# A change to a kernel

A Trainium2 kernel in raw Bass. Each change is traced through the code before it is run; then its result is given, and at the end why.

## The inputs

From the reference program:

~~~python
kernel_name = 'mk_xattn_ffn_d1_seqx_r8_2a81ad'
~~~

The reference program's inputs, by name, type and shape:

~~~text
x: float32 [128, 64, 128]
ctx_1024: float32 [128, 64, 128]
L0_xattn_Wq: float32 [128, 128]
L0_xattn_bq: float32 [128]
L0_xattn_Wk: float32 [128, 128]
L0_xattn_bk: float32 [128]
L0_xattn_Wv: float32 [128, 128]
L0_xattn_bv: float32 [128]
L0_ffn_W_router: float32 [8, 128]
L0_ffn_b_router: float32 [8]
L0_ffn_experts_inter: float32 [8, 128, 512]
L0_ffn_experts_out: float32 [8, 512, 128]
~~~

## The kernel

This version passes the check below. Parts that the changes do not touch are left out, as marked.

~~~python
import concourse.bass as bass
from concourse import mybir
from contextlib import ExitStack
F32 = mybir.dt.float32
F32R = mybir.dt.float32r
BF16 = mybir.dt.bfloat16
I32 = mybir.dt.int32
U32 = mybir.dt.uint32
ALU = mybir.AluOpType
ACT = mybir.ActivationFunctionType
AX = mybir.AxisListType
P = 128
BATCHES, SEQ, D = 128, 64, 128
HEADS, HD = 16, 8
EXPERTS, INNER, TOP_K = 8, 512, 2
TOKENS = BATCHES * SEQ
CAPACITY = -(-TOKENS * 5 // (EXPERTS * 4))
TILES = TOKENS // P
G = 4
CHUNKS = TILES // G
TOK = G * P
SLOTS = EXPERTS * CAPACITY
SLOT_TILES = CAPACITY // P
ROW_GATE, ROW_TOKEN, ROW = D, D + EXPERTS, D + EXPERTS + 8
PARTS = ROW // 16
NO_SLOT = 16384
LN_EPS, L2_EPS = 1e-5, 1e-12
RING = 6
ROWS_RING = 8
PLACES_RING = 4
IT = INNER // P
UNITS = [(0, 1), (1, 1)] + [(c, 2) for c in range(2, CHUNKS, 2)]
LAST = len(UNITS) - 1
DUO = 2 * G
PAIR = 2
GROUPS = SLOT_TILES // PAIR
ALL_GROUPS = EXPERTS * GROUPS
PG = PAIR * P
STEPS = range(-1, CHUNKS + 3)
def valid(chunk):
    return 0 <= chunk < CHUNKS
def after(engine, sem, number):
    if number >= 0:
        engine.wait_ge(sem, number + 1)
def unit_of(chunk):
    return chunk if chunk < 2 else chunk // 2 + 1
def scatters(u):
    return UNITS[u][1] * G * TOP_K
def may_be_full(u):
    return UNITS[u][0] * TOK * TOP_K >= SLOTS
def first_half(s):
    return next((u for u, (first, number) in enumerate(UNITS) if first + number + 1 == s), None)
def second_half(s):
    return first_half(s - 1)
def tiles(u):
    first, number = UNITS[u]
    return slice(first % 2 * G, first % 2 * G + number * G)
class Local:
    def __init__(self, engine, sem):
        self.engine, self.sem, self.count, self.named = engine, sem, 0, {}
    def add(self, instruction, name=None):
        instruction.then_inc(self.sem, 1)
        self.count += 1
        self.named[name] = self.count
    def wait(self, name=None):
        self.engine.wait_ge(self.sem, self.named[name] if name else self.count)
def build(nc, x, ctx_t, wq_t, bq, wkv_t, bkv, wr_t, br, w_in, w_out, out, slots):
    with ExitStack() as stack:
        def sb(name, shape, dt=F32):
            return stack.enter_context(nc.sbuf_tensor(name, shape, dt))
        def sem(name):
            return stack.enter_context(nc.semaphore(name))
# ... lines 73 to 87 left out
        before = sb("before", [P, P], BF16)
        ones = sb("ones", [P, P], BF16)
        iota8 = sb("iota8", [P, EXPERTS])
        slot_no = sb("slot_no", [P, SLOT_TILES])
        token_no = sb("token_no", [P, TILES], I32)
        zeros = sb("zeros", [P, D])
        x_sb = sb("x_sb", [P, RING, G, D])
        ct_sb = sb("ct_sb", [P, RING, TOK])
        rows = sb("rows", [P, ROWS_RING, G, ROW])
        xn = sb("xn", [P, 2, G, D])
        xnt = sb("xnt", [P, TOK])
        qt = sb("qt", [P, 2, TOK])
        kvb = sb("kvb", [P, 2, G, 2, D])
        sq = sb("sq", [P, G, 2, D])
# ... lines 102 to 104 left out
        state = sb("state", [P, 2, G, D])
        x1t = sb("x1t", [P, TOK])
        sums = sb("sums", [P, 2, 2, G, 6])
        mean_var = sb("mean_var", [P, 2, 2, G, 2])
# ... lines 109 to 124 left out
        earlier = sb("earlier", [P, 2, EXPERTS], BF16)
# ... lines 126 to 129 left out
        fewest = sb("fewest", [1, LAST + 1], I32)
# ... lines 131 to 139 left out
        filled = sb("filled", [P, EXPERTS, SLOT_TILES], U32)
# ... lines 141 to 147 left out
        ps0, ps1, ps2, ps3 = [stack.enter_context(nc.psum_tensor(f"ps{i}", [P, 1024], F32)) for i in range(4)]
        ps_kv = ps0[:, :].rearrange("p (g a d) -> p g a d", g=G, a=2)
        ps_state = ps1[:, :].rearrange("p (h g d) -> p h g d", h=2, g=G)
        ps_t, ps_q = ps2[:, 0:512], ps2[:, 512:1024]
        ps_o = ps3[:, 0:512].rearrange("p (g d) -> p g d", g=G)
        ps_logit = ps3[:, 512:512 + DUO * EXPERTS].rearrange("p (g e) -> p g e", g=DUO)
        ps_rank = ps3[:, 768:768 + DUO * EXPERTS].rearrange("p (g e) -> p g e", g=DUO)
        ps_last = ps3[:, 896:896 + EXPERTS]
        ps_count = ps3[:, 912:912 + EXPERTS]
        HALF = IT * PG // 2
        def output_at(i):
            return 0 if i == 1 else i - 2 if i > 2 else -1
        def turned(t):
            e, g = t // GROUPS, t % GROUPS
            u = e * (GROUPS + 1) + g + (g >= 2)
            return ps2[:, 512 * (u % 2):512 * (u % 2) + PG]
        def centred(e):
            return (ps0, ps1, ps2)[min(e, 2)][:, 0:INNER]
# ... lines 166 to 172 left out
        rows_sent = [sem(f"rows_sent{u}") for u in range(LAST + 1)]
# ... lines 174 to 176 left out
        kv_projected, q_projected, qt_made = map(sem, ("kv_projected", "q_projected", "qt_made"))
# ... lines 178 to 182 left out
        x1_turned, x1t_made, logits_ready = map(sem, ("x1_turned", "x1t_made", "logits_ready"))
        var_ready, std_ready, scales_ready = map(sem, ("var_ready", "std_ready", "scales_ready"))
        shift_ready, exp_ready, routed_ready, earlier_ready, rank_ready, rank_taken, place_ready = map(
            sem, ("shift_ready", "exp_ready", "routed_ready", "earlier_ready", "rank_ready", "rank_taken", "place_ready"))
        last_summed, last_counted, all_summed, slots_ready = map(
            sem, ("last_summed", "last_counted", "all_summed", "slots_ready"))
        pads_cleared = sem("pads_cleared")
        dve_order = sem("dve_order")
# ... lines 191 to 205 left out
        def norms_of(s):
            return slice(0 if valid(s + 1) else 1, 2 if valid(s - 2) else 1)
        block = stack.enter_context(nc.Block())
        @block.sync
        def _(sp):
            def load(u):
                first, number = UNITS[u]
                last, b = first + number - 1, first % RING
                if last >= RING:
                    after(sp, x1_made, last - RING)
                    after(sp, kv_projected, last - RING)
                if u > 0:
                    sp.dma_start(x_sb[:, b:b + number], x_q[first // 2][:, first % 2:first % 2 + number]) \
                        .then_inc(x_loaded[u], 16)
                sp.dma_start(ct_sb[:, b:b + number, :], ctx_t[:, first * TOK:(first + number) * TOK]
                             .rearrange("d (k t) -> d k t", k=number)).then_inc(ct_loaded[u], 16)
            def store(u):
                if u is None:
                    return
                first, number = UNITS[u]
                b = first % ROWS_RING
                after(sp, place_ready, u)
                sp.dma_start(out_q[first // 2][:, first % 2:first % 2 + number], rows[:, b:b + number]) \
                    .then_inc(x1_stored[u], 16)
            def load_weights(e):
                par = e % 2
                sp.dma_start(wi_sb[:, par, :], w_in[e]).then_inc(weights_loaded[par], 16)
                sp.dma_start(wo_sb[:, par, :].rearrange("p (t h) -> p t h", t=IT),
                             w_out[e].rearrange("p (t h) -> p t h", t=IT)).then_inc(weights_loaded[par], 16)
            def load_slots(e):
                par = e % 2
                sp.dma_start(xg[:, par, 0:PAIR, :], slots_e[e][:, 0:PAIR, :]).then_inc(xg_begun[par], 16)
                sp.dma_start(xg[:, par, PAIR:SLOT_TILES, :], slots_e[e][:, PAIR:SLOT_TILES, :]) \
                    .then_inc(xg_loaded[par], 16)
            sp.dma_start(bkv_sb[:, :], bkv.rearrange("(a d) -> a d", a=1).broadcast_to([P, 2 * D])) \
                .then_inc(bias_loaded, 16)
            sp.dma_start(wkv_sb[:, :], wkv_t).then_inc(kv_consts_loaded, 16)
            load(0)
            sp.dma_start(br_sb[:, :], br.rearrange("(a d) -> a d", a=1).broadcast_to([P, EXPERTS])) \
                .then_inc(small_loaded, 16)
            for s in STEPS:
                for u in range(1, LAST + 1):
                    if s == max(-1, UNITS[u][0] - 3):
                        load(u)
                store(second_half(s - 1))
                if s == 2:
                    sp.wait_ge(pads_cleared, 1)
                    sp.dma_start(out[TOKENS:TOKENS + P, 0:D], zeros[:, :]).then_inc(dummies_stored, 16)
                    for e in range(2):
                        load_weights(e)
            sp.wait_ge(slots_ready, 1)
            load_slots(0)
            store(LAST)
            sp.wait_ge(xg_loaded[0], 16)
            load_slots(1)
            for e in range(2, EXPERTS):
                sp.wait_ge(weights_low, 2 * (e - 2) + 2)
                load_weights(e)
                after(sp, group_turned, (e - 2) * GROUPS + GROUPS - 1)
                after(sp, gates_made, e - 2)
                sp.wait_ge(rows_added[e % 2], 16 * SLOT_TILES * (e // 2))
                load_slots(e)
        @block.gpsimd
        def _(pool):
            order = Local(pool, pool_order)
            pool.memset(ones[:, :], 1.0).then_inc(ones_made, 1)
            order.add(pool.memset(ident[:, :], 0.0))
            order.add(pool.memset(centre[:, :], -1.0 / D))
# ... lines 274 to 289 left out
            pool.iota(iota8[:, :], pattern=[[1, EXPERTS]], base=0, channel_multiplier=0,
                      allow_small_or_imprecise_dtypes=True)
            pool.iota(slot_no[:, :], pattern=[[1, SLOT_TILES]], base=0, channel_multiplier=SLOT_TILES,
                      allow_small_or_imprecise_dtypes=True)
            pool.iota(token_no[:, :], pattern=[[DUO * P * PARTS, TILES // DUO], [PARTS, DUO]], base=0,
                      channel_multiplier=DUO * PARTS)
            pool.iota(token[:, :, :], pattern=[[0, EXPERTS], [0, SLOT_TILES]], base=TOKENS * PARTS,
                      channel_multiplier=PARTS)
            pool.memset(zeros[:, :], 0.0)
            pool.memset(rows[:, :, :, ROW_TOKEN + 1:ROW], 0.0)
            pool.drain().then_inc(pads_cleared, 1)
            def keep_pace(u, pair):
                c = sum(UNITS[u]) + 1
                if pair == 1 and valid(c):
                    after(pool, x1_made, c)
                if pair == 2 and valid(c + 2):
                    after(pool, q_projected, c + 2)
                if pair == 3 and valid(c + 3):
                    after(pool, kv_projected, c + 3)
                if pair == 4 and valid(c + 1):
                    after(pool, attended, c + 1)
                if pair == 5 and valid(c + 2):
                    after(pool, state_summed, c + 2)
                if pair == 6:
                    if valid(c + 3):
                        after(pool, q_projected, c + 3)
                    elif valid(c + 1):
                        after(pool, x1_made, c + 1)
                if pair == 7:
                    if valid(c + 4):
                        after(pool, kv_projected, c + 4)
                    elif valid(c + 2):
                        after(pool, x1_made, c + 2)
            def scatter(u):
                first, number = UNITS[u]
                for j in range(scatters(u)):
                    c = first + j // (G * TOP_K)
                    if j % 2 == 0:
                        keep_pace(u, j // 2)
                    pool.indirect_dma_start(
                        slots[:, :], bass.IndirectOffsetOnAxis(ap=place_no[:, u % PLACES_RING, j:j + 1], axis=0),
                        rows[:, c % ROWS_RING, j // TOP_K % G, :], None, bounds_check=SLOTS - 1, oob_is_err=False,
                    ).then_inc(rows_sent[u], 16)
            for u in range(LAST + 1):
                if not may_be_full(u):
                    after(pool, place_ready, u)
                    scatter(u)
                elif u < LAST:
                    after(pool, place_ready, u)
                    least = pool.value_load(fewest[0:1, u:u + 1])
                    with pool.If(least < CAPACITY):
                        scatter(u)
                        pool.wait_ge(rows_sent[u], 16 * scatters(u))
                else:
                    for w in range(LAST + 1):
                        if not may_be_full(w):
                            pool.wait_ge(rows_sent[w], 16 * scatters(w))
                    pool.wait_ge(last_counted, 1)
                    least = pool.value_load(fewest[0:1, u:u + 1])
                    with pool.If(least < CAPACITY):
                        after(pool, place_ready, u)
                        scatter(u)
                        pool.wait_ge(rows_sent[u], 16 * scatters(u))
                        pool.sem_inc(slots_ready, 1)
                    with pool.Else():
                        pool.sem_inc(slots_ready, 1)
            for u in range(LAST + 1):
                pool.wait_ge(x1_stored[u], 16)
            pool.wait_ge(dummies_stored, 16)
            for e in range(EXPERTS):
                after(pool, gates_made, e)
                if e > 0:
                    pool.wait_ge(rows_added[(e - 1) % 2], 16 * SLOT_TILES * ((e - 1) // 2 + 1))
                for j in range(SLOT_TILES):
                    if j % PAIR == 0:
                        after(pool, y_made, e * GROUPS + j // PAIR)
# ... lines 366 to 370 left out
            for b in range(2):
                pool.wait_ge(rows_added[b], 16 * SLOT_TILES * (EXPERTS // 2))
        @block.scalar
        def _(act):
# ... lines 375 to 380 left out
            def roots(s):
                if valid(s + 1) or valid(s - 2):
                    after(act, var_ready, s + 1)
                    after(act, scales_ready, s)
                    act.activation(std[:, norms_of(s), :], mean_var[:, s % 2, norms_of(s), :, 1], ACT.Sqrt,
                                   bias=eps_sb[:, :]).then_inc(std_ready, 1)
            def norm1(n):
                after(act, scales_ready, n)
                after(act, x_turned, n - 2)
                for g in range(G):
                    ins = act.activation(xn[:, n % 2, g, :], x_sb[:, n % RING, g, :], ACT.Identity,
                                         scale=inv[:, (n - 1) % ROWS_RING, 0, g:g + 1], bias=shift[:, (n - 1) % 2, g:g + 1])
                ins.then_inc(x_normed, 1)
            def high_part(e, which):
                par = e % 2
                if which == 0:
                    after(act, wi_centred, e)
                    act.copy(wi_hi[:, par, :], centred(e)).then_inc(weights_high, 1)
                else:
                    act.wait_ge(weights_loaded[par], 32 * (e // 2 + 1))
                    act.copy(wo_hi[:, par, :], wo_sb[:, par, :]).then_inc(weights_high, 1)
            for s in STEPS:
# ... lines 403 to 431 left out
                if valid(s):
# ... lines 433 to 435 left out
                    after(act, attended, s - 2)
                    act.activation(qt[:, s % 2, :], ps_q, ACT.Identity, bias=bq_sb[:, :]).then_inc(qt_made, 1)
                if valid(n):
                    norm1(n)
# ... lines 440 to 450 left out
            for i in range(1, ALL_GROUPS + 2):
# ... lines 452 to 460 left out
                if 0 <= y:
                    e = y // GROUPS
                    if y % GROUPS == 0:
                        after(act, gates_made, e)
                        if e >= 2:
                            act.wait_ge(rows_added[e % 2], 16 * SLOT_TILES * (e // 2))
                    after(act, y_turned, y)
                    for q in range(PAIR):
# ... lines 469 to 473 left out
                if i < ALL_GROUPS:
                    after(act, up_done, i)
                    after(act, down_done, i - 2)
                    act.activation(hid_hi[:, i % 2, :], [ps0, ps1][i % 2][:, :], ACT.Relu).then_inc(hid_high, 1)
                if i < ALL_GROUPS and i % GROUPS < 2 and 1 < i // GROUPS + 1 < EXPERTS:
                    high_part(i // GROUPS + 1, i % GROUPS)
        @block.vector
        def _(dve):
            order = Local(dve, dve_order)
            order.add(dve.memset(earlier[:, 0, :], 0.0))
            def spread(scalars, t):
                return scalars.broadcast_to([P, t.stop - t.start, EXPERTS])
            def stats(n):
                dve.wait_ge(x_loaded[unit_of(n)], 16)
                for g in range(G):
                    ins = dve.bn_stats(sums[:, (n - 1) % 2, 0, g, :], x_sb[:, n % RING, g, :])
                order.add(ins, "sums 1")
            def means(s):
                order.wait("sums 1" if valid(s + 1) else "sums 2")
                for ln in range(2)[norms_of(s)]:
                    for g in range(G):
                        ins = dve.bn_aggr(mean_var[:, s % 2, ln, g, :], sums[:, s % 2, ln, g, :])
                ins.then_inc(var_ready, 1)
            def invert(s):
                after(dve, std_ready, s + 1)
                order.add(dve.reciprocal(inv[:, s % ROWS_RING, norms_of(s), :], std[:, norms_of(s), :]), "inverse")
            def shift_means(s):
                order.wait("inverse")
                if valid(s + 1):
                    dve.scalar_tensor_tensor(shift[:, s % 2, :], mean_var[:, s % 2, 0, :, 0], -1.0,
                                             inv[:, s % ROWS_RING, 0, :], ALU.mult, ALU.mult).then_inc(scales_ready, 1)
                else:
                    dve.sem_inc(scales_ready, 1)
            def sum_squares(s):
                after(dve, kv_squared, s)
                order.add(dve.tensor_reduce(ss[:, :, :, :], sq[:, :, :, :].rearrange("p g a (h i) -> p g a h i", i=HD),
                                            AX.X, ALU.add), "squares")
            def guard_norms(s):
                order.wait("squares")
                dve.tensor_scalar(ss[:, :, :, :], ss[:, :, :, :], L2_EPS * L2_EPS, None, ALU.max).then_inc(norms_ready, 1)
            def mask_state(a):
                after(dve, state_summed, a)
                after(dve, attended, a - 1)
                dve.tensor_tensor(state[:, :, :, :].rearrange("p h g d -> p (h g) d"),
                                  ps_state.rearrange("p h g d -> p (h g) d"),
                                  head_mask[:, None, :].broadcast_to([P, 2 * G, D]),
                                  ALU.mult).then_inc(state_made, 1)
            def norm_products(s):
                after(dve, kv_rooted, s)
                order.add(dve.tensor_tensor(key_scale[:, :, :], kv_norm[:, :, 0, :], kv_norm[:, :, 1, :], ALU.mult), "norms")
            def invert_norms(s):
                order.wait("norms")
                order.add(dve.reciprocal(key_scale[:, :, :], key_scale[:, :, :]), "key scale")
            def scale_keys(s):
                after(dve, kv_copied, s)
                order.wait("key scale")
                keys = kvb[:, s % 2, :, 0, :].rearrange("p g (h i) -> p g h i", i=HD)
                dve.tensor_tensor(keys, keys, key_scale[:, :, :, None].broadcast_to([P, G, HEADS, HD]),
                                  ALU.mult).then_inc(kn_made, 1)
            def residual(a):
                after(dve, attended, a)
                if a >= ROWS_RING:
                    w = unit_of(a - ROWS_RING)
                    dve.wait_ge(x1_stored[w], 16)
                    dve.wait_ge(rows_sent[w], 16 * scatters(w))
                dve.tensor_tensor(rows[:, a % ROWS_RING, :, 0:D], x_sb[:, a % RING], ps_o, ALU.add).then_inc(x1_made, 1)
            def stats2(a):
                after(dve, x1_made, a)
                for g in range(G):
                    ins = dve.bn_stats(sums[:, a % 2, 1, g, :], rows[:, a % ROWS_RING, g, 0:D])
                order.add(ins, "sums 2")
            def inverse2(u):
                first, number = UNITS[u]
                k = (first + 2) % ROWS_RING
                return inv[:, k:k + number, 1, :]
            def by_chunk(tile):
                return tile.rearrange("p (k g) e -> p k g e", g=G)
            def scale_logits(u, part):
                first, number = UNITS[u]
                if u == LAST:
                    first, number = first + part - 1, 1
                t = slice(first % 2 * G, first % 2 * G + number * G)
                k = (first + 2) % ROWS_RING
                after(dve, logits_ready, first + number - 1)
                order.add(dve.tensor_tensor(by_chunk(scaled[:, t, :]), by_chunk(ps_logit[:, t, :]),
                                            inv[:, k:k + number, 1, :, None].broadcast_to([P, number, G, EXPERTS]),
                                            ALU.mult), "scaled")
            def experts_of(t, signal):
                order.wait("scaled")
                order.add(dve.tensor_tensor(logit[:, t, :], scaled[:, t, :], spread(br_sb[:, None, :], t), ALU.add), "logits")
                order.wait("logits")
                for g in range(t.start, t.stop):
                    ins = dve.max(best[:, g, :], logit[:, g, :])
                order.add(ins, "best")
                order.wait("best")
                ins = dve.tensor_tensor(shifted[:, t, :], logit[:, t, :], spread(best[:, t, 0:1], t), ALU.subtract)
                if signal is not None:
                    ins.then_inc(signal, 1)
                for g in range(t.start, t.stop):
                    ins = dve.max_index(best_no[:, g, :], best[:, g, :], logit[:, g, :])
                order.add(ins, "best numbers")
            def choices_of(t):
                number = t.stop - t.start
                order.wait("best numbers")
                order.add(dve.tensor_tensor(
                    chosen[:, t, :, :], best_no[:, t, 0:TOP_K, None].broadcast_to([P, number, TOP_K, EXPERTS]),
                    iota8[:, None, None, :].broadcast_to([P, number, TOP_K, EXPERTS]), ALU.is_equal), "chosen")
                order.add(dve.tensor_scalar(first_slot[:, t, :], best_no[:, t, 0:TOP_K], float(CAPACITY), float(NO_SLOT),
                                            ALU.mult, ALU.add), "first slots")
                order.wait("chosen")
                order.add(dve.tensor_tensor(either[:, t, :], chosen[:, t, 0, :], chosen[:, t, 1, :], ALU.add), "either")
            def step(s):
                n, a, l = s + 1, s - 1, s - 2
                p1, p2 = first_half(s), second_half(s)
                if p1 is not None:
                    early, late = (slice(0, G), slice(G, DUO)) if p1 == LAST else (None, tiles(p1))
                if p2 is not None:
                    first, number = UNITS[p2]
                    t, k, columns = tiles(p2), first % ROWS_RING, number * G * TOP_K
                if s == CHUNKS + 1:
                    dve.wait_ge(last_summed, 1)
                    scale_logits(p1, 1)
                    dve.tensor_reduce(fewest[0:1, LAST:LAST + 1], ps_last[0:1, :], AX.X, ALU.min).then_inc(last_counted, 1)
                if valid(n):
                    stats(n)
                if p2 is not None:
                    after(dve, exp_ready, p2)
                    order.wait("either")
                    dve.scalar_tensor_tensor(routed[:, t, :], expo[:, t, :], 0.0, either[:, t, :], ALU.is_gt,
                                             ALU.mult).then_inc(routed_ready, 1)
                    order.add(dve.tensor_reduce(total[:, t], expo[:, t, :], AX.X, ALU.add), "total")
                if valid(n) or valid(l):
                    means(s)
                if p2 is not None:
                    after(dve, routed_ready, p2)
                    order.add(dve.tensor_reduce(in_chunk[:, :], routed[:, t, :].rearrange("p g e -> p e g"),
                                                AX.X, ALU.add), "in chunk")
                if valid(s):
                    sum_squares(s)
                if p2 is not None:
                    order.wait("in chunk")
                    dve.tensor_tensor(earlier[:, 1 - p2 % 2, :], earlier[:, p2 % 2, :], in_chunk[:, :],
                                      ALU.add).then_inc(earlier_ready, 1)
                    order.wait("total")
                    order.add(dve.reciprocal(total[:, t], total[:, t]), "inverse total")
                elif valid(n) or valid(l):
                    invert(s)
                if valid(s):
                    guard_norms(s)
                if p2 is not None:
                    after(dve, rank_ready, p2)
                    order.add(dve.scalar_tensor_tensor(fits[:, t, :], ps_rank[:, t, :], float(CAPACITY), routed[:, t, :],
                                                       ALU.is_lt, ALU.mult), "fits")
                    if may_be_full(p2) and p2 < LAST:
                        dve.tensor_reduce(fewest[0:1, p2:p2 + 1], ps_rank[0:1, t.start, :], AX.X, ALU.min)
                    if valid(n) or valid(l):
                        invert(s)
                    order.wait("fits")
                    dve.scalar_tensor_tensor(place[:, t, :], ps_rank[:, t, :], -float(NO_SLOT), fits[:, t, :], ALU.add,
                                             ALU.mult).then_inc(rank_taken, 1)
                if valid(n) or valid(l):
                    shift_means(s)
                if s == CHUNKS + 1:
                    experts_of(early, None)
                    choices_of(early)
                if p2 is not None:
                    order.wait("inverse total")
                    order.add(dve.tensor_tensor(coef[:, 0:number, :], total[:, t].rearrange("p (k g) -> p k g", g=G),
                                                inverse2(p2), ALU.mult), "coef")
                if valid(a):
                    mask_state(a)
                if p2 is not None:
                    after(dve, rank_taken, p2)
                    order.add(dve.tensor_tensor(
                        place_k[:, t, :, :], chosen[:, t, :, :],
                        place[:, t, None, :].broadcast_to([P, number * G, TOP_K, EXPERTS]), ALU.mult), "places by choice")
                if valid(s):
                    norm_products(s)
                if p2 is not None:
                    order.wait("coef")
                    dve.tensor_tensor(rows[:, k:k + number, :, ROW_GATE:ROW_TOKEN], by_chunk(expo[:, t, :]),
                                      coef[:, 0:number, :, None].broadcast_to([P, number, G, EXPERTS]), ALU.mult)
                    order.wait("places by choice")
                    order.add(dve.tensor_reduce(place_f[:, t, :], place_k[:, t, :, :], AX.X, ALU.add), "slots")
                if valid(s):
                    invert_norms(s)
                if p2 is not None:
                    dve.tensor_copy(rows[:, k:k + number, :, ROW_TOKEN].rearrange("p k g -> p (k g)").bitcast(I32),
                                    token_no[:, first * G:(first + number) * G])
                    order.wait("slots")
                    if p2 >= PLACES_RING:
                        dve.wait_ge(rows_sent[p2 - PLACES_RING], 16 * scatters(p2 - PLACES_RING))
                    dve.tensor_tensor(place_no[:, p2 % PLACES_RING, 0:columns],
                                      place_f[:, t, :].rearrange("p g k -> p (g k)"),
                                      first_slot[:, t, :].rearrange("p g k -> p (g k)"), ALU.add).then_inc(place_ready, 1)
                if valid(s):
                    scale_keys(s)
                if p1 is not None:
                    scale_logits(p1, 2)
                if valid(a):
                    residual(a)
                if p1 is not None:
                    experts_of(late, shift_ready)
                if valid(a):
                    stats2(a)
                if p1 is not None:
                    choices_of(late)
            def split_biases():
# ... lines 682 to 684 left out
                for r in range(3):
                    order.add(dve.tensor_copy(bkv_part[:, r, :], left[:, :]))
                    order.wait()
                    if r == 0:
                        order.add(dve.tensor_scalar(bkv_rows[:, :], bkv_part[:, r, :], ident[:, r:r + 1], None, ALU.mult))
                    else:
                        order.add(dve.scalar_tensor_tensor(bkv_rows[:, :], bkv_part[:, r, :], ident[:, r:r + 1],
                                                           bkv_rows[:, :], ALU.mult, ALU.add))
# ... lines 693 to 697 left out
                dve.sem_inc(bias_ready, 1)
            def low_part(e, which):
                par = e % 2
                after(dve, weights_high, 2 * e + which)
                if which == 0:
                    dve.tensor_tensor(wi_lo[:, par, :], centred(e), wi_hi[:, par, :].bitcast(F32),
                                      ALU.subtract).then_inc(weights_low, 1)
                else:
                    dve.tensor_tensor(wo_lo[:, par, :], wo_sb[:, par, :], wo_hi[:, par, :].bitcast(F32),
                                      ALU.subtract).then_inc(weights_low, 1)
            split_biases()
            for s in STEPS:
                if s == 0:
                    dve.wait_ge(small_loaded, 16 * 4)
                if s == 2:
                    dve.wait_ge(pads_cleared, 1)
                    dve.wait_ge(wr_turned, 1)
                    dve.tensor_copy(wr_mid[:, :], ps_logit[:, 0, :]).then_inc(wr_ready, 1)
                step(s)
            low_part(0, 0)
            dve.wait_ge(all_summed, 1)
            order.add(dve.tensor_tensor(filled[:, :, :], slot_no[:, None, :].broadcast_to([P, EXPERTS, SLOT_TILES]),
                                        ps_count[:, :, None].broadcast_to([P, EXPERTS, SLOT_TILES]), ALU.is_lt), "filled")
            def turned_low(t):
                after(dve, xgt_high, t)
                dve.tensor_tensor(xgt_lo[:, t % 2, :], turned(t),
                                  xgt_hi[:, t % 2, :].bitcast(F32), ALU.subtract).then_inc(xgt_low, 1)
            def gates_of(e):
                par = e % 2
                dve.wait_ge(xg_loaded[par], 16 * (e // 2 + 1))
                if e >= 2:
                    after(dve, y_made, (e - 2) * GROUPS + GROUPS - 1)
                dve.tensor_copy(gate[:, par, :], xg[:, par, :, ROW_GATE + e])
                if e == 0:
                    order.wait("filled")
                dve.copy_predicated(token[:, e, :], filled[:, e, :],
                                    xg[:, par, :, ROW_TOKEN].bitcast(I32)).then_inc(gates_made, 1)
            turned_low(0)
            low_part(0, 1)
            dve.wait_ge(high_half, 1)
            dve.scalar_tensor_tensor(hid_lo[:, 0, 0:HALF], ps0[:, 0:HALF], 0.0, hid_hi[:, 0, 0:HALF].bitcast(F32),
                                     ALU.max, ALU.subtract).then_inc(low_half, 1)
            after(dve, hid_high, 0)
            dve.scalar_tensor_tensor(hid_lo[:, 0, HALF:], ps0[:, HALF:], 0.0, hid_hi[:, 0, HALF:].bitcast(F32),
                                     ALU.max, ALU.subtract).then_inc(hid_low, 1)
            turned_low(1)
            low_part(1, 0)
            gates_of(0)
            low_part(1, 1)
            for i in range(1, ALL_GROUPS):
                t = i + 1
                if t < ALL_GROUPS:
                    turned_low(t)
                    if t % GROUPS == 1:
                        gates_of(t // GROUPS)
                after(dve, hid_high, i)
                after(dve, down_done, i - 2)
                dve.scalar_tensor_tensor(hid_lo[:, i % 2, :], [ps0, ps1][i % 2][:, :], 0.0,
                                         hid_hi[:, i % 2, :].bitcast(F32), ALU.max,
                                         ALU.subtract).then_inc(hid_low, 1)
                if i % GROUPS < 2 and 1 < i // GROUPS + 1 < EXPERTS:
                    low_part(i // GROUPS + 1, i % GROUPS)
        @block.tensor
        def _(pe):
            def idle_products(number):
                for _ in range(number):
                    pe.matmul(ps1[:, INNER:INNER + P], ones[:, :], ones[:, :], start=True, stop=True)
            pe.wait_ge(ones_made, 1)
            idle_products(24)
            pe.wait_ge(consts_made, 2)
            def centre_wi(e):
                pe.wait_ge(weights_loaded[e % 2], 32 * (e // 2 + 1))
                pe.matmul(centred(e), centre[:, :], wi_sb[:, e % 2, :], start=True, stop=True).then_inc(wi_centred, 1)
            for s in STEPS:
                n, a, l = s + 1, s - 1, s - 2
                u = second_half(s)
                if valid(a):
                    after(pe, kn_made, a)
                    after(pe, state_made, a - 1)
                    for g in range(G):
                        for h in range(2):
                            half = slice(SEQ * h, SEQ * (h + 1))
                            ins = pe.matmul(ps_state[:, h, g, :], kvb[half, a % 2, g, 0, :], kvb[half, a % 2, g, 1, :],
                                            start=True, stop=True)
                    ins.then_inc(state_summed, 1)
                if valid(l):
                    after(pe, x1_made, l)
                    after(pe, xnt_made, min(s, CHUNKS - 1))
                    after(pe, x1t_made, l - 1)
                    for g in range(G):
                        ins = pe.transpose(ps_t[:, P * g:P * (g + 1)], rows[:, l % ROWS_RING, g, 0:D], ident[:, :])
                    ins.then_inc(x1_turned, 1)
                if s == 0:
                    pe.wait_ge(small_loaded, 16 * 4)
                    pe.matmul(ps_logit[:, 0, :], centre[:, :], wr_sb[:, :], start=True, stop=True).then_inc(wr_turned, 1)
                if valid(s):
                    after(pe, xnt_made, s)
                    after(pe, qt_made, s - 1)
                    pe.matmul(ps_q, wq_sb[:, :], xnt[:, :], start=True, stop=True).then_inc(q_projected, 1)
                if valid(n):
                    if s == -1:
                        pe.wait_ge(kv_consts_loaded, 16)
                    pe.wait_ge(ct_loaded[unit_of(n)], 16)
                    after(pe, kv_copied, s)
                    for g in range(G):
                        bank = ps0[:, 256 * g:256 * (g + 1)]
                        pe.matmul(bank, ct_sb[:, n % RING, P * g:P * (g + 1)], wkv_sb[:, :], start=True, stop=False)
                        if n == 0 and g == 0:
                            pe.wait_ge(bias_ready, 1)
                        ins = pe.matmul(bank, ones[:, :], bkv_rows[:, :], start=False, stop=True)
                    ins.then_inc(kv_projected, 1)
                if u is not None:
                    after(pe, routed_ready, u)
                    t = tiles(u)
                    pe.matmul(ps_rank[:, t, :], before[:, :], routed[:, t, :], start=True, stop=False)
                    for g in range(1, t.stop - t.start):
                        pe.matmul(ps_rank[:, t.start + g:t.stop, :], ones[:, :], routed[:, t.start:t.stop - g, :],
                                  start=False, stop=False)
                    pe.matmul(ps_rank[:, t, :], ones[:, :],
                              earlier[:, u % 2, None, :].broadcast_to([P, t.stop - t.start, EXPERTS]),
                              start=False, stop=True).then_inc(rank_ready, 1)
                if s == CHUNKS:
                    after(pe, kv_copied, CHUNKS - 1)
                    centre_wi(0)
                if valid(l):
                    if l == 0:
                        pe.wait_ge(wr_ready, 1)
                    after(pe, x1t_made, l)
                    if u is not None:
                        after(pe, rank_taken, u)
                    if s == CHUNKS + 1:
                        pe.wait_ge(last_counted, 1)
                    for g in range(G):
                        ins = pe.matmul(ps_logit[:, l % 2 * G + g, :], x1t[:, P * g:P * (g + 1)], wr_mid[:, :],
                                        start=True, stop=True)
                    ins.then_inc(logits_ready, 1)
                if s == CHUNKS + 1:
                    after(pe, state_made, CHUNKS - 1)
                    centre_wi(1)
                    idle_products(10)
                if valid(a):
                    after(pe, qt_made, a)
                    after(pe, state_made, a)
                    after(pe, x1_made, a - 1)
                    for g in range(G):
                        for h in range(2):
                            tokens = slice(P * g + SEQ * h, P * g + SEQ * (h + 1))
                            ins = pe.matmul(ps_o[SEQ * h:SEQ * (h + 1), g, :], qt[:, a % 2, tokens], state[:, h, g, :],
                                            start=True, stop=True)
                    ins.then_inc(attended, 1)
                if s == CHUNKS:
                    after(pe, rank_taken, u)
                    after(pe, earlier_ready, u)
                    pe.matmul(ps_last, ones[:, :], earlier[:, 1 - u % 2, :], start=True, stop=True).then_inc(last_summed, 1)
                if valid(n):
                    after(pe, x_normed, n)
                    if valid(l):
                        after(pe, x1t_made, l)
                    elif valid(s):
                        after(pe, xnt_made, s)
                    for g in range(G):
                        ins = pe.transpose(ps_t[:, P * g:P * (g + 1)], xn[:, n % 2, g, :], ident[:, :])
                    ins.then_inc(x_turned, 1)
            idle_products(5)
            after(pe, rank_taken, LAST)
            after(pe, earlier_ready, LAST)
            pe.matmul(ps_count, ones[:, :], earlier[:, 1 - LAST % 2, :], start=True, stop=True).then_inc(all_summed, 1)
            idle_products(36)
            def turn_back(y):
                after(pe, yt_made, y)
                after(pe, y_made, y - 2)
                for q in range(PAIR):
                    ins = pe.transpose(ps3[:, 512 * (y % 2) + PG + P * q:512 * (y % 2) + PG + P * (q + 1)],
                                       yt[:, y % 2, P * q:P * (q + 1)], ident[:, :])
                ins.then_inc(y_turned, 1)
            def turn(t):
                e, g = t // GROUPS, t % GROUPS
                if g < 2:
                    pe.wait_ge((xg_begun, xg_loaded)[g][e % 2], 16 * (e // 2 + 1))
                if g == 3 and e + 1 < EXPERTS:
                    after(pe, weights_low, 2 * (e + 1))
                else:
                    after(pe, xgt_low, t - 1 if g == 2 else t - 2)
                for q in range(PAIR):
                    ins = pe.transpose(turned(t)[:, P * q:P * (q + 1)],
                                       xg[:, e % 2, g * PAIR + q, 0:D], ident[:, :])
                ins.then_inc(group_turned, 1)
            def up(i, k):
                par = i // GROUPS % 2
                bank = [ps0, ps1][i % 2][:, PG * k:PG * (k + 1)]
                w_hi, w_lo = (w[:, par, P * k:P * (k + 1)] for w in (wi_hi, wi_lo))
                pe.matmul(bank, w_hi, xgt_hi[:, i % 2, :], start=True, stop=False)
                pe.matmul(bank, w_hi, xgt_lo[:, i % 2, :], start=False, stop=False)
                return pe.matmul(bank, w_lo, xgt_hi[:, i % 2, :], start=False, stop=True)
            def down(m, k):
                par = m // GROUPS % 2
                bank = ps3[:, 512 * (m % 2):512 * (m % 2) + PG]
                h_hi, h_lo = (h[:, m % 2, PG * k:PG * (k + 1)] for h in (hid_hi, hid_lo))
                w_hi, w_lo = (w[:, par, D * k:D * (k + 1)] for w in (wo_hi, wo_lo))
                pe.matmul(bank, w_hi, h_hi, start=(k == 0), stop=False)
                pe.matmul(bank, w_hi, h_lo, start=False, stop=False)
                return pe.matmul(bank, w_lo, h_hi, start=False, stop=(k == IT - 1))
            turn(0)
            after(pe, weights_low, 0)
            after(pe, xgt_low, 0)
            for k in range(IT):
                ins = up(0, k)
                if k == IT // 2 - 1:
                    ins.then_inc(up_half, 1)
            ins.then_inc(up_done, 1)
            turn(1)
            after(pe, weights_low, 1)
            for k in range(IT):
                if k == 0:
                    pe.wait_ge(low_half, 1)
                if k == IT // 2:
                    after(pe, hid_low, 0)
                ins = down(0, k)
            ins.then_inc(down_done, 1)
            for i in range(1, ALL_GROUPS + 2):
# ... lines 918 to 920 left out
                if i < ALL_GROUPS:
# ... lines 922 to 928 left out
                    for k in range(IT):
                        ins = up(i, k)
                        if k == 1 and 0 <= y:
                            turn_back(y)
                    ins.then_inc(up_done, 1)
                    if i % GROUPS == 0 and 1 < e + 1 < EXPERTS:
                        centre_wi(e + 1)
                elif 0 <= y:
                    turn_back(y)
                if 0 < m < ALL_GROUPS:
# ... lines 939 to 945 left out
def kernel(x, ctx_1024, L0_xattn_Wq, L0_xattn_bq, L0_xattn_Wk, L0_xattn_bk, L0_xattn_Wv, L0_xattn_bv,
# ... lines 947 to 964 left out
    drams = [nc.dram_tensor(name + "_dram", a.shape, F32, kind="ExternalInput").ap() for name, a in arrays.items()]
    out = nc.dram_tensor("out_dram", (TOKENS + P, ROW), F32, kind="ExternalOutput").ap()
    slots = nc.dram_tensor("slots_dram", (SLOTS, ROW), F32).ap()
# ... lines 968 to 972 left out
~~~

## The check

Each version is built for the chip and then run in the instruction-level simulator with its race detector on. The run must end, and the outputs must be finite and agree with the reference within bounds. A version can fail by a data race, a semaphore race, a deadlock, NaN or inf, wrong values, a read of memory that it has not written, or a refusal by the build. The simulator fills memory that was never written with NaN and refuses most reads of bytes that still belong to an earlier tile. The race detector takes semaphore waits and drains, with what follows from them, as order. Queue order serves between TensorE's matmuls and transposes, except in the row-tile case below; on another engine it does not order a compute instruction's write after an earlier compute instruction's read, whatever the distance. It also counts as data races, when nothing orders them, two engines on one PSUM bank and 32-partition quadrant, reads included; two matmuls from different row tiles of one tiling mode into one bank and quadrant; and two Pool instructions in which different Q7 cores both read or both write the same 16 partitions, the cores being counted from each operand's start partition. A wait on an engine's compute instruction covers its earlier compute instructions. Most reads of SBUF or PSUM bytes last written under another tensor's name are refused, padding included.

## Change 1, to the kernel above

~~~diff
--- before.py
+++ after.py
@@ -32,6 +32,7 @@
 UNITS = [(0, 1), (1, 1)] + [(c, 2) for c in range(2, CHUNKS, 2)]
 LAST = len(UNITS) - 1
 DUO = 2 * G
+UNASKED = SLOT_TILES * EXPERTS // TOP_K * 9 // 8
 PAIR = 2
 GROUPS = SLOT_TILES // PAIR
 ALL_GROUPS = EXPERTS * GROUPS
@@ -46,8 +47,10 @@
     return chunk if chunk < 2 else chunk // 2 + 1
 def scatters(u):
     return UNITS[u][1] * G * TOP_K
+def unasked(u):
+    return min(max(UNASKED - UNITS[u][0] * G, 0) * TOP_K, scatters(u))
 def may_be_full(u):
-    return UNITS[u][0] * TOK * TOP_K >= SLOTS
+    return unasked(u) < scatters(u)
 def first_half(s):
     return next((u for u, (first, number) in enumerate(UNITS) if first + number + 1 == s), None)
 def second_half(s):
@@ -320,9 +323,9 @@
                         after(pool, kv_projected, c + 4)
                     elif valid(c + 2):
                         after(pool, x1_made, c + 2)
-            def scatter(u):
+            def scatter(u, begin, end):
                 first, number = UNITS[u]
-                for j in range(scatters(u)):
+                for j in range(begin, end):
                     c = first + j // (G * TOP_K)
                     if j % 2 == 0:
                         keep_pace(u, j // 2)
@@ -331,24 +334,23 @@
                         rows[:, c % ROWS_RING, j // TOP_K % G, :], None, bounds_check=SLOTS - 1, oob_is_err=False,
                     ).then_inc(rows_sent[u], 16)
             for u in range(LAST + 1):
-                if not may_be_full(u):
+                if u < LAST:
                     after(pool, place_ready, u)
-                    scatter(u)
-                elif u < LAST:
-                    after(pool, place_ready, u)
+                    scatter(u, 0, unasked(u))
+                if u < LAST and may_be_full(u):
                     least = pool.value_load(fewest[0:1, u:u + 1])
                     with pool.If(least < CAPACITY):
-                        scatter(u)
+                        scatter(u, unasked(u), scatters(u))
                         pool.wait_ge(rows_sent[u], 16 * scatters(u))
-                else:
-                    for w in range(LAST + 1):
-                        if not may_be_full(w):
-                            pool.wait_ge(rows_sent[w], 16 * scatters(w))
+                if u == LAST:
+                    for w in range(LAST):
+                        if unasked(w):
+                            pool.wait_ge(rows_sent[w], 16 * unasked(w))
                     pool.wait_ge(last_counted, 1)
                     least = pool.value_load(fewest[0:1, u:u + 1])
                     with pool.If(least < CAPACITY):
                         after(pool, place_ready, u)
-                        scatter(u)
+                        scatter(u, 0, scatters(u))
                         pool.wait_ge(rows_sent[u], 16 * scatters(u))
                         pool.sem_inc(slots_ready, 1)
                     with pool.Else():
@@ -590,10 +592,6 @@
                 if p2 is not None:
                     first, number = UNITS[p2]
                     t, k, columns = tiles(p2), first % ROWS_RING, number * G * TOP_K
-                if s == CHUNKS + 1:
-                    dve.wait_ge(last_summed, 1)
-                    scale_logits(p1, 1)
-                    dve.tensor_reduce(fewest[0:1, LAST:LAST + 1], ps_last[0:1, :], AX.X, ALU.min).then_inc(last_counted, 1)
                 if valid(n):
                     stats(n)
                 if p2 is not None:
@@ -604,6 +602,8 @@
                     order.add(dve.tensor_reduce(total[:, t], expo[:, t, :], AX.X, ALU.add), "total")
                 if valid(n) or valid(l):
                     means(s)
+                if s == CHUNKS + 1:
+                    experts_of(early, None)
                 if p2 is not None:
                     after(dve, routed_ready, p2)
                     order.add(dve.tensor_reduce(in_chunk[:, :], routed[:, t, :].rearrange("p g e -> p e g"),
@@ -620,12 +620,15 @@
                     invert(s)
                 if valid(s):
                     guard_norms(s)
+                if p2 == LAST:
+                    low_part(0, 0)
                 if p2 is not None:
                     after(dve, rank_ready, p2)
                     order.add(dve.scalar_tensor_tensor(fits[:, t, :], ps_rank[:, t, :], float(CAPACITY), routed[:, t, :],
                                                        ALU.is_lt, ALU.mult), "fits")
                     if may_be_full(p2) and p2 < LAST:
-                        dve.tensor_reduce(fewest[0:1, p2:p2 + 1], ps_rank[0:1, t.start, :], AX.X, ALU.min)
+                        dve.tensor_reduce(fewest[0:1, p2:p2 + 1], ps_rank[0:1, t.start + unasked(p2) // TOP_K, :],
+                                          AX.X, ALU.min)
                     if valid(n) or valid(l):
                         invert(s)
                     order.wait("fits")
@@ -634,7 +637,6 @@
                 if valid(n) or valid(l):
                     shift_means(s)
                 if s == CHUNKS + 1:
-                    experts_of(early, None)
                     choices_of(early)
                 if p2 is not None:
                     order.wait("inverse total")
@@ -668,6 +670,10 @@
                                       first_slot[:, t, :].rearrange("p g k -> p (g k)"), ALU.add).then_inc(place_ready, 1)
                 if valid(s):
                     scale_keys(s)
+                if s == CHUNKS:
+                    dve.wait_ge(last_summed, 1)
+                    scale_logits(LAST, 1)
+                    dve.tensor_reduce(fewest[0:1, LAST:LAST + 1], ps_last[0:1, :], AX.X, ALU.min).then_inc(last_counted, 1)
                 if p1 is not None:
                     scale_logits(p1, 2)
                 if valid(a):
@@ -714,10 +720,6 @@
                     dve.wait_ge(wr_turned, 1)
                     dve.tensor_copy(wr_mid[:, :], ps_logit[:, 0, :]).then_inc(wr_ready, 1)
                 step(s)
-            low_part(0, 0)
-            dve.wait_ge(all_summed, 1)
-            order.add(dve.tensor_tensor(filled[:, :, :], slot_no[:, None, :].broadcast_to([P, EXPERTS, SLOT_TILES]),
-                                        ps_count[:, :, None].broadcast_to([P, EXPERTS, SLOT_TILES]), ALU.is_lt), "filled")
             def turned_low(t):
                 after(dve, xgt_high, t)
                 dve.tensor_tensor(xgt_lo[:, t % 2, :], turned(t),
@@ -740,6 +742,9 @@
             after(dve, hid_high, 0)
             dve.scalar_tensor_tensor(hid_lo[:, 0, HALF:], ps0[:, HALF:], 0.0, hid_hi[:, 0, HALF:].bitcast(F32),
                                      ALU.max, ALU.subtract).then_inc(hid_low, 1)
+            dve.wait_ge(all_summed, 1)
+            order.add(dve.tensor_tensor(filled[:, :, :], slot_no[:, None, :].broadcast_to([P, EXPERTS, SLOT_TILES]),
+                                        ps_count[:, :, None].broadcast_to([P, EXPERTS, SLOT_TILES]), ALU.is_lt), "filled")
             turned_low(1)
             low_part(1, 0)
             gates_of(0)
@@ -761,7 +766,7 @@
         def _(pe):
             def idle_products(number):
                 for _ in range(number):
-                    pe.matmul(ps1[:, INNER:INNER + P], ones[:, :], ones[:, :], start=True, stop=True)
+                    pe.matmul(ps_q[:, 0:P], ones[:, :], ones[:, :], start=True, stop=True)
             pe.wait_ge(ones_made, 1)
             idle_products(24)
             pe.wait_ge(consts_made, 2)
@@ -787,6 +792,11 @@
                     for g in range(G):
                         ins = pe.transpose(ps_t[:, P * g:P * (g + 1)], rows[:, l % ROWS_RING, g, 0:D], ident[:, :])
                     ins.then_inc(x1_turned, 1)
+                if s == CHUNKS:
+                    after(pe, qt_made, CHUNKS - 1)
+                    idle_products(35)
+                if s == CHUNKS + 1:
+                    idle_products(8)
                 if s == 0:
                     pe.wait_ge(small_loaded, 16 * 4)
                     pe.matmul(ps_logit[:, 0, :], centre[:, :], wr_sb[:, :], start=True, stop=True).then_inc(wr_turned, 1)
@@ -831,6 +841,9 @@
                         ins = pe.matmul(ps_logit[:, l % 2 * G + g, :], x1t[:, P * g:P * (g + 1)], wr_mid[:, :],
                                         start=True, stop=True)
                     ins.then_inc(logits_ready, 1)
+                if s == CHUNKS:
+                    after(pe, earlier_ready, u)
+                    pe.matmul(ps_last, ones[:, :], earlier[:, 1 - u % 2, :], start=True, stop=True).then_inc(last_summed, 1)
                 if s == CHUNKS + 1:
                     after(pe, state_made, CHUNKS - 1)
                     centre_wi(1)
@@ -846,9 +859,7 @@
                                             start=True, stop=True)
                     ins.then_inc(attended, 1)
                 if s == CHUNKS:
-                    after(pe, rank_taken, u)
-                    after(pe, earlier_ready, u)
-                    pe.matmul(ps_last, ones[:, :], earlier[:, 1 - u % 2, :], start=True, stop=True).then_inc(last_summed, 1)
+                    idle_products(16)
                 if valid(n):
                     after(pe, x_normed, n)
                     if valid(l):
@@ -859,10 +870,6 @@
                         ins = pe.transpose(ps_t[:, P * g:P * (g + 1)], xn[:, n % 2, g, :], ident[:, :])
                     ins.then_inc(x_turned, 1)
             idle_products(5)
-            after(pe, rank_taken, LAST)
-            after(pe, earlier_ready, LAST)
-            pe.matmul(ps_count, ones[:, :], earlier[:, 1 - LAST % 2, :], start=True, stop=True).then_inc(all_summed, 1)
-            idle_products(36)
             def turn_back(y):
                 after(pe, yt_made, y)
                 after(pe, y_made, y - 2)
@@ -898,6 +905,7 @@
                 pe.matmul(bank, w_hi, h_lo, start=False, stop=False)
                 return pe.matmul(bank, w_lo, h_hi, start=False, stop=(k == IT - 1))
             turn(0)
+            idle_products(20)
             after(pe, weights_low, 0)
             after(pe, xgt_low, 0)
             for k in range(IT):
@@ -905,6 +913,9 @@
                 if k == IT // 2 - 1:
                     ins.then_inc(up_half, 1)
             ins.then_inc(up_done, 1)
+            after(pe, rank_taken, LAST)
+            after(pe, earlier_ready, LAST)
+            pe.matmul(ps_count, ones[:, :], earlier[:, 1 - LAST % 2, :], start=True, stop=True).then_inc(all_summed, 1)
             turn(1)
             after(pe, weights_low, 1)
             for k in range(IT):
~~~

### Trace

1. Hunks in order.
   - `UNASKED` and `unasked(u)`: the number of scatters per unit issued without a test; `may_be_full` is restated.
   - Pool: `scatter(u, begin, end)`, split issue, and waits on `rows_sent[w]` for `16 * unasked(w)`.
   - DVE: `last_summed`/`scale_logits(…,1)`/`fewest[LAST]` move from step 17 to step 16; `experts_of(early)` moves up within step 17; `low_part(0, 0)` moves into step 18; the `fewest` column reads another `ps_rank` tile; `filled` moves after `hid_low` 0.
   - PE: `idle_products` targets `ps_q[:, 0:P]`; more idle products; the `ps_last` matmul is earlier in step 16; the `ps_count` matmul moves after `up(0, …)`.

2. Constants. CAPACITY = 1280, SLOT_TILES = 10, CHUNKS = 16, SLOTS = 10240. UNITS has 9 entries with firsts 0,1,2,4,6,8,10,12,14, so LAST = 8. UNASKED = 10*8//2*9//8 = 45. `unasked`: units 0 and 1 give 8, units 2 to 5 give 16 (unit 5: 13*2 = 26, capped), unit 6 gives (45-40)*2 = 10, units 7 and 8 give 0. `may_be_full` is true for 6, 7, 8; the old test `first*1024 >= 10240` gives the same units.

3. Can skipping the tail of unit 6 lose rows? The test reads `ps_rank[0:1, 0 + 5, :]`, row 0 of tile 5. Scatters 0..9 cover tiles 0..4. The matmuls give tile 5 the sums of tiles 0..4 plus `earlier`; row 0 of `ps_rank` is used in the same role as the old read at `t.start`. If the minimum is at least 1280, no later token fits. Index 5 is below 8. The extra unconditional scatters carry places past 10239 where full, and `bounds_check=SLOTS - 1` drops them.

4. Pool semaphores. For unit 6, ten increments of 16 give 160; if the branch is taken, six more give 256, and `pool.wait_ge(rows_sent[u], 16 * scatters(u))` waits for all of them. The later wait for 160 is therefore either exactly all increments, or comes after a wait for all. No mixture is possible. Unit 7 has no unconditional scatters and is guarded by `if unasked(w)`. Does DVE wait on a conditional count? `residual(15)` uses `unit_of(7)` = 4, and `place_no` for p2 = 8 uses `rows_sent[4]`; both are unconditional, 256. `fewest` for unit 6 is written before `place_ready`, which Pool waits on before `value_load`. `keep_pace` for unit 6 asks at most `x1_made` 15, made in DVE step 16, which needs no scatters of units 5 and up.

5. Step 16 DVE wait on `last_summed`: is there a cycle? Here p2 = 7 and p1 is None. PE before `ps_last` needs `kn_made` 15, `state_made` 14, `x1_made` 14 (DVE step 15), `qt_made` 15 (after `attended` 13), `routed_ready` 7, `kv_copied` 15, `x1t_made` 14, `rank_taken` 7, `earlier_ready` 7. The DVE ones precede its wait, being at or before the `rank_taken` line of step 16. `mask_state(15)` needs `state_summed` 15 and `attended` 14, both early enough on PE. `attended` 15 is used only by `residual(15)`, after the wait. The visible waits form no cycle.

6. Bank 7 (`ps3[:, 512:]`: logits, rank, last, count). The explicit `after(pe, rank_taken, u)` before `ps_last` is gone. In step 16, l = 14 is valid and u = 7, so the logits block just before it waits `after(pe, rank_taken, u)`, which covers DVE reads of `ps_rank`. DVE next touches the bank after `last_summed`. PE next writes it in step 17 after `pe.wait_ge(last_counted, 1)`, incremented by the reduce that follows `scale_logits`; that wait covers both reads. `start=True` on `ps_last` clears bits only, and the logits keep their data.

7. Operands of the moved `scale_logits(LAST, 1)`: first = 14, number = 1, t = 0:4, k = 0, `logits_ready` 15, met in step 16 before `last_summed`. `inv[:, 0, 1]` is written by `invert(16)` with slice(1, 2), and `shift_means(16)` waits "inverse" before it. `scaled[:, 0:4]` was last read in step 15, followed by `order.wait("logits")`. In step 17 `means` waits "sums 2", the last add of step 16's `stats2(15)`, so earlier DVE reads, the `first_slot` read by `place_no` included, are complete.

8. `experts_of(early)` earlier in step 17. It waits "scaled", whose name still points to step 16 since part 2 comes later. `shifted[:, 0:4]` was last read for unit 7, and `exp_ready` 7 was waited on in step 16. The old `best_no` reads are covered by "either" in step 16. `choices_of(early)` still waits "best numbers", recorded before the "inverse" add. `shift_ready` is raised by the late half, which follows the early one.

9. Idle products in `ps2[:, 512:640]`, bank 5. The first 24 precede any use. The 35 in step 16 follow `after(pe, qt_made, CHUNKS - 1)`, so the last ScalarE read of `ps_q` is finished. Later ones at steps 16 and 17 and after the loop have no reader. `turn(0)` is in `ps2[:, 0:256]`, bank 4; the 20 idle products follow in bank 5, and `turn(1)` uses bank 5 only afterwards, on the same queue. Reads of `turned(0)` are in bank 4. All have K = 128, hence no row-tile clash. `ones` is Pool-written and awaited by `ones_made`.

10. `low_part(0, 0)` in step 18. The name is defined before the step loop runs. It needs `weights_high` 1, from `high_part(0, 0)`, which needs `wi_centred` 1 from PE step 16. Could ScalarE reach that copy only after something DVE makes later in step 18? The deciding ScalarE lines are left out (403 to 431, 440 to 450). Printed dependencies of the copy itself need nothing later. It reads `ps0` bank 0; PE overwrites that in `up(0)` after `after(pe, weights_low, 0)`.

11. `ps_count` and `filled`. PE waits `rank_taken` 8 and `earlier_ready` 8 after `up(0)`; both come from DVE step 18. DVE waits `all_summed` after `hid_low` 0, which needs only `up(0)` and ScalarE, so no cycle. `earlier[:, 1]` is final. Could PE write bank 7 during the `filled` read? `down(0)` and `turn_back(0)` use bank 6. `down(1)` uses bank 7 and reads `xgt_lo`-derived data from `hid_lo[:, 1]`, made by DVE after `filled`. The wait lines (922 to 928, 939 to 945) are left out, but that operand is needed before `down(1, 0)`, whose body has no wait inside. `gates_of(0)` follows `filled` and waits for it by name.

12. Weighing. The counts, bank ownership and same-engine orders all close on printed lines. The riskiest new access is DVE reading `ps_logit`/`ps_last` in step 16 beside PE, closed by `last_summed` before and `pe.wait_ge(last_counted, 1)` after. The residual doubt is the unseen place of ScalarE's `high_part(0, 0)` relative to the moved `low_part(0, 0)`. The forecast is that the version passes.

Verdict before the run: it passes the check (chance of passing: 85 in 100).

### Result

The version passed the check. It also gave the right result on a Trainium2 chip.

## Why change 1 passed

A near version failed with a data race:

~~~text
PsumBankConflict: PSUM bank conflict (core 0): DVE READ(ps3) and the earlier PE WRITE(ps3) both use PSUM bank 7, partitions 0-31, and nothing orders them: the earlier instruction is PE instruction #702 and engine DVE is only synchronized with PE instructions through #701.
Prior Instruction I-4297 :  PE Matmult wait:S[earlier_ready]>=8 out=[dt.float32@ps3_set+896:[[1024, 128], [1, 8]]] in=[dt.bfloat16@earlier_set:[[16, 128], [1, 8]], dt.bfloat16@ones_set:[[128, 128], [1, 128]]] start_tensor_calc=True stop_tensor_calc=True tile_size=(128, 128) tile_position=(0, 0)  update:S[last_summed]++1
[cut]
~~~

From that version to this one:

~~~diff
--- before.py
+++ after.py
@@ -672,6 +672,6 @@
                     scale_keys(s)
                 if s == CHUNKS:
+                    dve.wait_ge(last_summed, 1)
                     scale_logits(LAST, 1)
-                    dve.wait_ge(last_summed, 1)
                     dve.tensor_reduce(fewest[0:1, LAST:LAST + 1], ps_last[0:1, :], AX.X, ALU.min).then_inc(last_counted, 1)
                 if p1 is not None:
~~~

The risky place is bank 7 (`ps3[:, 512:1024]`), which holds both `ps_logit` and `ps_last`. In step 16 the change puts the `ps_last` matmul directly after the logits matmuls on TensorE, and DVE reads the logits with `scale_logits(LAST, 1)` in that same step.

The wait inside `scale_logits`, `logits_ready` >= 15, covers the logits matmuls only. The message fits: DVE was ordered through PE instruction #701, and #702, the matmul that increments `last_summed`, still writes bank 7 at `ps3_set+896`. The DVE read is that of `scale_logits(LAST, 1)`: the reduce follows the `last_summed` wait in both versions, and only `scale_logits` changes sides. The columns differ, but the check counts two engines on one bank and quadrant, and the Trainium skill's PSUM page says such a collision raises a hardware error on different addresses too.

Here `dve.wait_ge(last_summed, 1)` stands before `scale_logits(LAST, 1)`, so both bank 7 reads follow #702. On the other side, PE step 17 writes the bank only after `pe.wait_ge(last_counted, 1)`, which the later of the two reads raises. Before #702, `after(pe, rank_taken, u)` in the logits block covers the DVE rank reads. The wait cannot deadlock on the printed lines: `ps_last` needs `rank_taken` and `earlier_ready` of unit 7, both raised earlier in DVE step 16.

The trace in hindsight. The forecast was right. Steps 5 and 6 decided it: no cycle through `last_summed`, and "DVE next touches the bank after `last_summed`", which is the order the near version lacks. Recounted: `UNASKED` 45, unit 6 with 10 untested scatters (160, then 256), `logits_ready` 15, banks 4 and 5 for the two halves of `ps2`. Step 10 rested on left-out ScalarE lines for the place of `high_part(0, 0)`, and step 11 on left-out PE wait lines before `down(1)`. The pass settles both for the simulator: the moved `low_part(0, 0)` does not hang, and the `filled` read of bank 7 is not reported as a conflict. The stated chip run gave the right result as well.

To carry over. When a matmul is moved next to another that writes the same PSUM bank and quadrant, check that the first read there on another engine waits for the later matmul, or that the later matmul waits for that read, even if it reads only the earlier one's columns.
